# A change to a kernel

A Trainium2 kernel in raw Bass. Each change is traced through the code before it is run; then its result is given, and at the end why.

## The inputs

The reference program's inputs, by name, type and shape:

~~~text
x: float32 [8, 100, 512]
ctx_512: float32 [8, 361, 128]
L0_attn_w_qkv: float32 [1536, 512]
L0_attn_w_swiglu: float32 [4096, 512]
L0_attn_w_out: float32 [512, 2048]
L0_xattn_Wq: float32 [512, 512]
L0_xattn_Wkv_expand: float32 [1024, 128]
L0_xattn_Wout: float32 [512, 512]
L0_ffn_SU_ug: float32 [512]
L0_ffn_SU_dp: float32 [2048]
L0_ffn_Wscale_ug: float32 [4096]
L0_ffn_Wscale_dp: float32 [512]
L0_ffn_W_up: float32 [2048, 512]
L0_ffn_W_gate: float32 [2048, 512]
L0_ffn_W_down: float32 [512, 2048]
L1_attn_wq: float32 [512, 512]
L1_attn_wk: float32 [64, 512]
L1_attn_wv: float32 [64, 512]
L1_attn_wo: float32 [512, 512]
L1_attn_bq: float32 [512]
L1_attn_bk: float32 [64]
L1_attn_bv: float32 [64]
L1_xattn_Wq: float32 [2048, 512]
L1_xattn_w_kc_q: float32 [16, 128, 384]
L1_xattn_w_kc_kv: float32 [16, 128, 128]
L1_xattn_W_qr: float32 [16, 384, 64]
L1_xattn_W_kr: float32 [16, 128, 64]
L1_xattn_Wo: float32 [512, 2048]
L1_ffn_gate_w: float32 [512, 16]
L1_ffn_expert_bias: float32 [16]
L1_ffn_shared_gate_w: float32 [512, 256]
L1_ffn_shared_up_w: float32 [512, 256]
L1_ffn_shared_down_w: float32 [256, 512]
L1_ffn_experts_gate_up: float32 [16, 512, 512]
L1_ffn_experts_down: float32 [16, 256, 512]
L2_attn_W_qkv: float32 [1536, 512]
L2_attn_W_proj: float32 [512, 512]
L2_xattn_Wq: float32 [2048, 512]
L2_xattn_w_kc_q: float32 [16, 128, 384]
L2_xattn_w_kc_kv: float32 [16, 128, 128]
L2_xattn_W_qr: float32 [16, 384, 64]
L2_xattn_W_kr: float32 [16, 128, 64]
L2_xattn_Wo: float32 [512, 2048]
L2_ffn_A: float32 [8, 64, 512]
L2_ffn_B: float32 [8, 512, 64]
L2_ffn_Wr: float32 [8, 512]
L2_ffn_br: float32 [8]
L3_attn_wq: float32 [512, 512]
L3_attn_wk: float32 [512, 512]
L3_attn_wv: float32 [512, 512]
L3_attn_wo: float32 [512, 512]
L3_attn_bern_u: float32 [1, 16]
L3_xattn_Wq: float32 [512, 512]
L3_xattn_Wkv_expand: float32 [1024, 128]
L3_xattn_Wout: float32 [512, 512]
L3_ffn_gate_w: float32 [64, 512]
L3_ffn_gu_w: float32 [64, 256, 512]
L3_ffn_dp_w: float32 [64, 512, 128]
L3_ffn_sh_gate_w: float32 [128, 512]
L3_ffn_sh_up_w: float32 [128, 512]
L3_ffn_sh_down_w: float32 [512, 128]
L3_ffn_sh_gate1_w: float32 [1, 512]
~~~

## The kernel

This version passes the check below. Parts that the changes do not touch are left out, as marked.

~~~python
import numpy as np
import concourse.bass as bass
from concourse import mybir
ALU = mybir.AluOpType
ACT = mybir.ActivationFunctionType
F32 = mybir.dt.float32
U32 = mybir.dt.uint32
AX = mybir.AxisListType
NB, S, L, T, H2 = 8, 100, 361, 800, 400
SLOT, RING = 2048, 5
ARENA = 27200
NEG = -1.0e30
GATHERS, STORES = 10, 9
def fm(w):
    o, i = w.shape
    m = min(128, o)
    return w.reshape(o // m, m, i // 128, 128).transpose(3, 0, 2, 1).reshape(128, -1)
def tm(w):
    o, i = w.shape
    return w.T.reshape(i // 128, 128, o).transpose(1, 0, 2).reshape(128, -1)
def col(v):
    return v.reshape(-1, 128).T
def rows(v):
    return np.broadcast_to(v.reshape(1, -1), (128, v.size))
def hadamard(n):
    h = np.ones((1, 1), np.float32)
    while h.shape[0] < n:
        h = np.block([[h, h], [h, -h]])
    return h.astype(np.float32)
def swap_matrix(width):
    m = np.zeros((128, 128), np.float32)
    for p in range(128):
        m[p - p % width + (p % width + width // 2) % width, p] = 1.0
    return m
def rope32(pos, div):
    half = 16
    if div:
        inv = (np.float32(1.0) / np.float32(10000.0) ** (np.arange(0, 32, 2, dtype=np.float32) / np.float32(32))).astype(np.float32)
    else:
        inv = (np.float32(10000.0) ** (-np.arange(half, dtype=np.float32) / np.float32(half))).astype(np.float32)
    ang = (np.asarray(pos, np.float32)[None, :] * inv[:, None]).astype(np.float32)
    c, s = np.cos(ang), np.sin(ang)
    c = np.tile(np.concatenate([c, c], 0), (4, 1))
    s = np.tile(np.concatenate([-s, s], 0), (4, 1))
    return c.astype(np.float32), s.astype(np.float32)
def rope_mla(n, dim):
    inv = (np.float32(1.0) / np.float32(10000.0) ** (np.arange(0, dim, 2, dtype=np.float32) / np.float32(dim))).astype(np.float32)
    f = (np.arange(n, dtype=np.float32)[:, None] * inv[None, :]).astype(np.float32)
    return np.repeat(np.cos(f), 2, -1).T.astype(np.float32), np.repeat(np.sin(f), 2, -1).T.astype(np.float32)
# ... lines 50 to 56 stand in the diff
    c["ident"] = np.eye(128, dtype=np.float32)
    c["had"] = hadamard(128)
    c["nhad"] = -hadamard(128)
    c["swap32"] = swap_matrix(32)
    c["swap128"] = swap_matrix(128)
    c["cos1"], c["sin1"] = rope32(range(S), False)
    c["cos3"], c["sin3"] = rope32(range(S), True)
    co, si = rope_mla(L, 128)
    sg = np.where(np.arange(128) < 64, -1.0, 1.0).astype(np.float32)[:, None]
    c["cosk"], c["sink"] = co, si * sg
    co, si = rope_mla(S, 384)
    perm = q384()
    partner = (np.arange(384) + 192) % 384
    sign = np.where(partner < 192, -1.0, 1.0).astype(np.float32)[:, None]
    c["cosq"] = co[perm].reshape(3, 128, S).transpose(1, 0, 2).reshape(128, -1)
    c["sinq"] = (si[partner] * sign)[perm].reshape(3, 128, S).transpose(1, 0, 2).reshape(128, -1)
    cm = np.zeros((128, S), np.float32)
    cm[:S] = np.where(np.arange(S)[:, None] >= np.arange(S)[None, :], 0.0, NEG)
    c["causal"] = cm
    e = np.zeros((128, S), np.float32)
    e[S - 1] = 1.0
    c["lastrow"] = e
    c["iota"] = rows(np.arange(64, dtype=np.float32))
    sel = np.zeros((128, 4, 128), np.float32)
    for k in range(4):
        for p in range(128):
            sel[2 * k + p // 64, k, p] = 1.0
    c["sel8"] = sel.reshape(128, -1)
    c["tri"] = np.zeros((128, 64), np.float32)
    c["tri"][:64] = np.triu(np.ones((64, 64), np.float32), 1)
    c["thr"] = rows(128.0 * np.arange(7, dtype=np.float32))
    c["tiles"] = rows(np.arange(113, dtype=np.float32))
    c["slots"] = rows(np.arange(128, dtype=np.float32))
    c["lane"] = np.arange(128, dtype=np.float32)[:, None]
    c["token"] = np.arange(128, dtype=np.float32)[:, None] + 100 * np.arange(8, dtype=np.float32)[None, :]
    return c
def q384():
    b = np.arange(384).reshape(6, 64)
    return np.concatenate([np.concatenate([b[t], b[t + 3]]) for t in range(3)])
PARAMS = {
    "su": (4, lambda i: col(i["L0_ffn_SU_ug"])),
    "sud": (16, lambda i: col(i["L0_ffn_SU_dp"])),
    "wsu": (16, lambda i: col(i["L0_ffn_Wscale_ug"][:2048])),
    "wsg": (16, lambda i: col(i["L0_ffn_Wscale_ug"][2048:])),
    "wsd": (4, lambda i: col(i["L0_ffn_Wscale_dp"])),
    "bq": (4, lambda i: col(i["L1_attn_bq"])),
    "bk": (2, lambda i: col(np.tile(i["L1_attn_bk"].reshape(2, 1, 32), (1, 4, 1)).reshape(-1))),
    "bv": (64, lambda i: rows(i["L1_attn_bv"])),
    "g1w": (64, lambda i: tm(i["L1_ffn_gate_w"].T)),
    "g1b": (16, lambda i: rows(i["L1_ffn_expert_bias"])),
    "wr": (32, lambda i: tm(i["L2_ffn_Wr"])),
    "br": (8, lambda i: rows(i["L2_ffn_br"])),
    "bern": (16, lambda i: rows(i["L3_attn_bern_u"])),
    "g3w": (260, lambda i: tm(np.concatenate([i["L3_ffn_gate_w"], i["L3_ffn_sh_gate1_w"]]))),
}
def hs(h):
    return slice(H2 * h, H2 * h + H2)
def ss(b):
    return slice(S * b, S * b + S)
def bc(ap, shape, axis=1):
    return ap.unsqueeze(axis).to_broadcast(shape)
def v4(ap, a=4):
    return ap.rearrange("p (a b) -> p a b", a=a)
def pad_rows(parts):
    out = []
    for a in parts:
        b = np.zeros((128, a.shape[1]), np.float32)
# ... lines 124 to 193 left out
    def then_inc(self, sem, by):
        return self
    def wait_ge(self, sem, value):
        return self
# ... lines 198 to 229 left out
class Plan:
# ... lines 231 to 238 left out
        self.c, at = {}, 0
# ... lines 240 to 252 left out
        self.A = sb("A", ARENA)
        self.small = sb("small", 832)
        self.P = [en(nc.psum_tensor(f"P{i}", [128, 512], F32)) for i in range(8)]
# ... lines 256 to 280 left out
    def at(self, *item):
        return self.table.get(item)
# ... lines 283 to 287 left out
    def ps(self, *job):
        return self.P[self.bank_of.get(job, 0)]
# ... lines 290 to 304 left out
    def norm_of(self, c, Z, SQ=None, RS=None):
        c.Z = Z
        c.SQ = SQ if SQ is not None else self.ar(21600, 4, T)
        c.RS = RS if RS is not None else self.ar(24800, T)
# ... lines 309 to 350 left out
        c.before = [("o", n - 1, 3, 0)]
# ... lines 352 to 426 left out
    def moe_sub(self, n, pre, E, kk, nf, table):
# ... lines 428 to 432 left out
        if n == 5:
            c.SC, c.CB, c.MK, c.BI = self.ar(0, NB, E), self.ar(7800, NB, E + 1), self.ar(300, NB, E), self.ar(500, NB, E)
            c.MX, c.IX, c.IF, c.SS = self.ar(700, NB, 8), self.ar(800, NB, 8).bitcast(U32), self.ar(900, NB, 8), self.ar(1000, NB)
            c.router, c.width, c.bias = v4(self.c["g1w"]), E, None
        else:
            c.SC, c.CB, c.WK = self.ar(0, NB, E + 1), self.ar(600, NB, E + 1), self.ar(1200, NB, E)
            c.MX, c.SS, c.MK = self.ar(1800, NB, 8), self.ar(1950, NB), self.ar(2000, NB, E)
            c.router, c.width, c.bias = v4(self.c["g3w"]), E + 1, None
# ... lines 441 to 482 left out
    def sub8(self):
        c = Sub(8, "L2_ffn_")
        self.norm_of(c, self.ar(18400, 4, T))
        c.E, c.width, c.router, c.bias = 8, 8, v4(self.c["wr"]), self.c["br"]
# ... lines 487 to 504 left out
    def norms(self, c):
        return [[("norm_add", c, h), ("norm_centre", c, h), None, ("norm_scale", c, h)] for h in range(2)]
# ... lines 507 to 509 left out
    def l0_attn(self, c, tail):
# ... lines 511 to 529 left out
        for b in range(1, NB):
            side += [("prep", b), ("prep_turn", b - 1)]
        side.append(("prep_turn", NB - 1))
# ... lines 533 to 551 left out
    def values_steps(self, c):
        return [("vproj", c, b) for b in range(NB)]
# ... lines 554 to 585 left out
    def mla(self, c, tail):
        def made(h):
            if c.roped:
                return [("big", c, h, 0), ("big", c, h, 1), ("fold", c, h, 0), ("fold", c, h, 1)]
# ... lines 590 to 662 left out
    def moe(self, c, tail):
        yield from self.router_steps(c, tail)
        yield "choose", c
# ... lines 666 to 681 left out
        yield "listed", c
# ... lines 683 to 685 left out
        stages = ["fetch", None, None, "xturn", "up", None, "down", "give"]
# ... lines 687 to 722 left out
        self.at, self.ps = k.at, k.ps
# ... lines 724 to 726 left out
    def of(self, kind, *item):
        self.n += 1
        self.counts[kind] = self.counts.get(kind, 0) + 1
        sem = self.k.semaphore(f"{self.name}_{kind}")
        self.k.note((kind, *item), Event(sem, self.counts[kind], self.name, self.n))
        return sem, 1
    def wait_ge(self, event):
        if event is not None and self.reached.get(event.lane, 0) < event.n:
            self.reached[event.lane] = event.n
            self.e.wait_ge(event.sem, event.value)
# ... lines 737 to 742 left out
class TensorE(Lane):
    def steps(self):
        return {"begin": self.begin, "rms_sc": self.rms_sc, "proj": self.proj, "proj_in": self.proj, "glu": self.glu, "prep": self.prep,
                "prep_turn": self.prep_turn, "norm_centre": self.norm_centre, "norm_scale": self.norm_scale, "vproj": self.vproj,
                "rope": self.rope, "scores": self.scores, "shares": self.shares, "turn": self.turn, "values": self.values,
                "masks": self.masks, "wd_had": self.wd_had, "fglu": self.fglu, "pq": self.pq, "query": self.query, "plain": self.plain,
                "big": self.big, "fold": self.fold, "mscores": self.mscores, "mturn": self.mturn, "mvalues": self.mvalues,
                "latent": self.latent, "back": self.back, "router": self.router, "x_out": self.x_out, "shared": self.shared,
                "shared_down": self.shared_down, "ranks": self.ranks, "places": self.places, "by_token": self.by_token,
                "listed": self.listed, "indices": self.indices, "xturn": self.xturn, "up": self.up, "down": self.down,
# ... lines 753 to 779 left out
    def mean(self, SQ, h, *job):
        self.e.matmul(self.ps(*job)[:, 0:H2], self.c["mean"], SQ[:, 0, hs(h)], start=True, stop=True).then_inc(*self.of(*job))
    def rms_sc(self, c, w, h):
        self.take(("mean", "rms", w, h), ("std", "rms", w, h))
        self.wait_ge(self.at("consts"))
        self.wait_ge(self.at("sum", "rms", w, h))
        self.mean(c.SQ, h, "mean", "rms", w, h)
    def norm_centre(self, c, h):
        self.take(("mean", "mean", c.n, h), ("centred", c.n, h))
        self.wait_ge(self.at("sum", "mean", c.n, h))
        self.mean(c.SQ, h, "mean", "mean", c.n, h)
    def norm_scale(self, c, h):
        self.take(("mean", "var", c.n, h), ("std", "norm", c.n, h))
        self.wait_ge(self.at("sum", "var", c.n, h))
        self.mean(c.SQ, h, "mean", "var", c.n, h)
    def proj(self, p, m, h):
        P = self.take(("proj", p.name, m, h), ("ev", p.name, m, h))
# ... lines 797 to 819 left out
        P = self.take(("swap", "ctx", b), ("rsin", "ctx", b))
# ... lines 821 to 824 left out
    def prep_turn(self, b):
        P = self.take(("turn", "ctx", b), ("kt", b))
        ps = P[:, 0:384].rearrange("p (j d) -> p j d", j=3)
# ... lines 828 to 830 left out
    def vproj(self, c, b):
        P = self.take(("proj", "v", c.n, b), ("v", c.n, b))
# ... lines 833 to 840 left out
        P = self.take(("swap", c.n, w, m, h), ("rsin", c.n, w, m, h))
# ... lines 842 to 844 left out
    def scores(self, c, b):
        self.wait_ge(self.at(*c.q_done(b // 4)))
        self.wait_ge(self.at(*c.k_done(b // 4)))
        P = [self.take(("scores", c.n, b, j), ("masked", c.n, b, j)) for j in range(4)]
        for g in range(4):
            for j in range(4):
                rows = slice(32 * j, 32 * j + 32)
                i = self.e.matmul(P[j][0:S, c.nk * g:c.nk * g + c.nk], c.Q[rows, g, ss(b)],
                                  c.keys[rows, g * c.nt // 4, c.nk * b:c.nk * b + c.nk], start=True, stop=True)
# ... lines 854 to 868 left out
        P = self.take(("values", c.n, b), ("ot", c.n, b))
# ... lines 870 to 879 left out
        P = self.take(("proj", "wd", g, k), ("wd", g, k))
# ... lines 881 to 898 left out
        P = self.take(("fold", "pq", c.n, h), ("pq", c.n, h))
        ps = P[:, 0:384].rearrange("p (j d) -> p j d", j=3)
# ... lines 901 to 908 left out
        P = self.take(("proj", "mq", c.n, h, half), ("mq", c.n, h, half))
# ... lines 910 to 918 left out
        P = self.take(("fold", "m", c.n, h), ("mh", c.n, h))
# ... lines 920 to 928 left out
    def big(self, c, h, half):
        p = self.k.load(c.pre, "h", h)
        w = self.k.slot(p)[:, 512:896].rearrange("p (j c) -> p j c", j=3)
        for j in range(3):
            P = self.take(("fold", "big", c.n, h, half, j), ("qs", c.n, h, half, j))
            self.wait_ge(self.at("mq", c.n, h, half))
            self.e.matmul(P[:, 0:H2], w[:, j, :], c.QH[:, h % 2, hs(half)],
                          start=True, stop=True).then_inc(*self.of("fold", "big", c.n, h, half, j))
# ... lines 937 to 939 left out
        P = self.take(("fold", "qe", c.n, h, half), ("qe", c.n, h, half))
# ... lines 941 to 960 left out
        P = self.take(("values", c.n, g, b), ("ct", c.n, g, b))
# ... lines 962 to 981 left out
        P = self.take(("proj", "back", c.n, g, m, half), ("back", c.n, g, m, half))
# ... lines 983 to 989 left out
        P = self.take(("plan", "router", c.n, b), ("logits", c.n, b))
# ... lines 991 to 993 left out
        P = self.take(("turn", "xout", c.n, b), ("xt", c.n, b))
# ... lines 995 to 1010 left out
        P = self.take(("proj", "sdown", c.n, b), ("acc", c.n, b, -1))
# ... lines 1012 to 1017 left out
            q.free = p.free
    def ranks(self, c):
        for g in range(2):
            P = self.take(("turn", "mask", c.n, g), ("mask", c.n, g))
            self.wait_ge(self.at("chosen", c.n))
            self.turns([(P[0:c.E, ss(b)], c.MK[0:S, 4 * g + b, :]) for b in range(4)], S, "turn", "mask", c.n, g)
    def places(self, c):
        P = self.take(("plan", "tri", c.n), ("end", c.n))
        self.wait_ge(self.at("tiles_of", c.n))
        self.e.matmul(P[0:c.E, 0:1], self.c["tri"][0:c.E, 0:c.E], self.k.small[0:c.E, 8:9], start=True,
                      stop=True).then_inc(*self.of("plan", "tri", c.n))
    def by_token(self, c):
        per = min(512 // c.E, NB)
        for g in range(0, NB, per):
            P = self.take(("turn", "slots", c.n, g), ("slots", c.n, g))
            self.wait_ge(self.at("slot_of", c.n))
            self.turns([(P[0:S, c.E * b:c.E * b + c.E], c.RK[0:c.E, ss(g + b)]) for b in range(per)], c.E, "turn", "slots", c.n, g)
    def listed(self, c):
        P = self.take(("plan", "list", c.n), ("token_of", c.n))
        last = NB * c.kk - 1
        for n in range(last + 1):
            b, j = n // c.kk, n % c.kk
            self.wait_ge(self.at("place_hot", c.n, b))
            self.wait_ge(self.at("tile_hot", c.n, n))
            self.e.matmul(P[:, 0:c.NT], c.OB[0:S, b % 4, j, :], c.OA[0:S, n % 6, 0:c.NT], start=n == 0,
                          stop=n == last).then_inc(*self.of("plan", "list", c.n, n))
    def indices(self, c):
        P = self.take(("plan", "ends", c.n), ("ends", c.n))
        self.wait_ge(self.at("ended", c.n))
        self.e.matmul(P[:, 0:c.NO], self.c["mean"][0:c.E, :], c.CM[0:c.E, 0:c.NO], start=True, stop=True).then_inc(*self.of("plan", "ends", c.n))
    def xturn(self, c, i):
        P = self.take(("turn", "x", c.n, i), ("xf", c.n, i))
        self.wait_ge(self.at("got_x", c.n, i))
        self.turns([(P[:, 128 * k:128 * k + 128], c.XG[:, i % 4, 128 * k:128 * k + 128]) for k in range(4)], 128, "turn", "x", c.n, i)
    def up(self, c, i):
        w = c.places()[i % c.R][0][:, 0:1024 * c.nf].rearrange("p (m k c) -> p m k c", m=2 * c.nf, k=4)
        xf = v4(c.XF[:, i % 2, :])
        P = self.take(("proj", "eup", c.n, i), ("eglu", c.n, i))
        self.wait_ge(self.at("xf", c.n, i))
        self.wait_ge(self.at("got_w", c.n, i))
        for m in range(2 * c.nf):
            for k in range(4):
                ins = self.e.matmul(P[:, 128 * m:128 * m + 128], w[:, m, k, :], xf[:, k, :], start=k == 0, stop=k == 3)
        ins.then_inc(*self.of("proj", "eup", c.n, i))
    def down(self, c, i):
        w = c.places()[i % c.R][0][:, 1024 * c.nf:1536 * c.nf].rearrange("p (f n) -> p f n", f=c.nf)
        P = self.take(("proj", "edown", c.n, i), ("y", c.n, i))
        self.wait_ge(self.at("eglu", c.n, i))
        self.chain(P[:, :], [(c.HI[:, i % 2, 128 * f:128 * f + 128], w[:, f, :]) for f in range(c.nf)], "proj", "edown", c.n, i)
    def combine(self, c, b):
        P = self.take(("turn", "acc", c.n, b), ("z", c.n, b))
        ps = v4(P[:, 0:4 * S])
        self.wait_ge(self.at("col", c.n, 2 * c.kk - 2 + b // 4))
        self.turns([(ps[:, k, :], c.ACC[0:S, b, 128 * k:128 * k + 128]) for k in range(4)], S, "turn", "acc", c.n, b)
    def gates(self, c):
        for b in range(NB):
            P = self.take(("turn", "gate", b), ("gt", b))
            self.wait_ge(self.at("gate", c.n))
            self.turns([(P[0:8, 0:S], c.OH[0:S, b, :])], S, "turn", "gate", b)
    def masks(self, c, m, h):
        P = self.take(("plan", "gb", m, h), ("masked", 8, m, h))
        self.wait_ge(self.at("gt", 4 * h + 3))
        self.e.matmul(P[:, 0:H2], v4(self.c["sel8"])[0:8, m, :], c.GT[0:8, hs(h)], start=True,
                      stop=True).then_inc(*self.of("plan", "gb", m, h))
# ... lines 1082 to 1088 stand in the diff
                "shared": self.shared, "shared_down": self.shared_down, "gates_out": self.gates_out, "xturn": self.xturn,
                "up": self.up, "down": self.down, "gates": self.gates}
    def begin_at(self, e):
        super().begin_at(e)
        self.stores = 0
    def begin(self, c):
        if c.n < 2:
            self.wait_ge(self.at("consts2" if c.n else "consts"))
    def copy(self, out, in_, *item):
        self.e.activation(out, in_, ACT.Copy).then_inc(*self.of(*item))
    def rms_sq(self, c, w, h):
        if w == "x":
            self.wait_ge(self.at("x", -1, h))
        else:
            for m in range(4):
                self.wait_ge(self.at("ev", ("qkv", "qk".index(w)), m, h))
        self.e.activation(c.SQ[:, :, hs(h)], c.rms[w][0][:, :, hs(h)], ACT.Square).then_inc(*self.of("sq", "rms", w, h))
    def rms_sc(self, c, w, h):
        self.wait_ge(self.at("mean", "rms", w, h))
        P = self.ps("mean", "rms", w, h)
        RS = c.RX if w == "x" else c.RS
        self.e.activation(RS[:, hs(h)], P[:, 0:H2], ACT.Sqrt, bias=self.c["eps"][:, 0:1]).then_inc(*self.of("std", "rms", w, h))
        if w == "x":
            return
        D = c.rms[w][1][:, :, hs(h)]
        self.wait_ge(self.at("xn", w, h))
        self.e.activation(D, D, ACT.Exp if w == "k" else ACT.Sigmoid).then_inc(*self.of("act", w, h))
# ... lines 1116 to 1125 stand in the diff
        for item in p.clear(h):
            self.wait_ge(self.at(*item))
        self.wait_ge(self.at("proj", p.name, m, h))
        P, out = self.ps("proj", p.name, m, h)[:, 0:H2], p.out(m, h)
        if p.finish in ("bk", "bq"):
            i = self.e.activation(out, P, ACT.Identity, bias=self.c[p.finish][:, m:m + 1])
        elif p.finish == "scale512":
            i = self.e.activation(out, P, ACT.Copy, scale=float(np.float32(1.0) / np.sqrt(np.float32(512))))
        else:
            i = self.e.activation(out, P, ACT.Copy)
        i.then_inc(*self.of("ev", p.name, m, h))
    def glu(self, c, g, m, h):
        n = glu_turn(g, m, h)
        if n >= 2:
            self.wait_ge(self.at("glu", *glu_item(n - 2)))
        self.wait_ge(self.at("proj", "gate", g, m, h))
        P = self.ps("proj", "gate", g, m, h)
        self.e.activation(c.G[:, n % 2, :], P[:, 0:H2], ACT.Silu).then_inc(*self.of("silu", g, m, h))
    def prep_turn(self, b):
        ps = self.ps("turn", "ctx", b)[:, 0:384].rearrange("p (j d) -> p j d", j=3)
        self.wait_ge(self.at("turn", "ctx", b))
        self.e.activation(self.k.kt[:, b, 0:2, :], ps[:, 0:2, :], ACT.Copy)
        self.copy(self.k.kt[0:L - 256, b, 2, :], ps[0:L - 256, 2, :], "kt", b)
    def vproj(self, c, b):
        if c.vbias is None:
            self.wait_ge(self.at("proj", "v", c.n, b))
            self.copy(c.V[0:c.nk, b, :, :], self.ps("proj", "v", c.n, b)[0:c.nk, 0:c.vn].rearrange("p (a b) -> p a b", b=32), "v", c.n, b)
    def exps(self, c, b):
        e, m = c.E[b % 4], c.M[b % 6]
        scale = float(np.float32(1.0) / np.sqrt(np.float32(32)))
        self.wait_ge(self.at("max", c.n, b))
        for h in range(16):
            i = self.e.activation(e[0:S, h, 0:c.nk], e[0:S, h, 0:c.nk], ACT.Exp, scale=scale, bias=m[0:S, h:h + 1],
                                  accum_out=m[0:S, 16 + h:17 + h])
        i.then_inc(*self.of("exps", c.n, b))
    def turn(self, c, b):
        for g in (1, 3):
            self.wait_ge(self.at("turn", c.n, b, g))
            if b >= 2:
                self.wait_ge(self.at("values", c.n, b - 2))
            self.copy(c.PT[b % 2][0:c.nk, 4 * g:4 * g + 4, :], v4(self.ps("turn", c.n, b, g)[0:c.nk, 0:4 * S]), "pt", c.n, b, g)
    def values(self, c, b):
        self.wait_ge(self.at("values", c.n, b))
        self.copy(c.OT[:, :, ss(b)], v4(self.ps("values", c.n, b)[:, 0:4 * S]), "ot", c.n, b)
    def wd_had(self, c, g, k):
        if k % 2:
            self.wait_ge(self.at("proj", "wd", g, k))
            if g < 2:
                self.wait_ge(self.at("x", 1, 1))
            self.copy(c.B1[:, 4 * g + k, :], self.ps("proj", "wd", g, k)[:, :], "wd", g, k)
    def fglu(self, c, f, h):
        n = 2 * f + h
        G = self.k.small[:, 32:832].rearrange("p (a t) -> p a t", a=2)
        if n >= 2:
            self.wait_ge(self.at("fglu", f - 1, h))
        self.wait_ge(self.at("proj", "fgate", f, h))
        P = self.ps("proj", "fgate", f, h)
        self.e.activation(G[:, n % 2, :], P[:, 0:H2], ACT.Silu, scale=self.c["wsg"][:, f:f + 1]).then_inc(*self.of("fsilu", f, h))
    def pq(self, c, h):
        self.wait_ge(self.at("fold", "pq", c.n, h))
        if h >= 2:
            self.wait_ge(self.at("fold", "qe" if c.roped else "m", c.n, h - 2, *([1] if c.roped else [])))
        self.copy(c.PQ[:, h % 2, :], self.ps("fold", "pq", c.n, h)[:, 0:384], "pq", c.n, h)
    def query(self, c, h, half):
# ... lines 1190 to 1194 left out
    def mscores(self, c, g, b):
        pm = v4(c.Pm[:, b % 2, :])
        m = self.k.small[:, 64 * (b % 2):64 * (b % 2) + 64]
        for i in range(4):
            self.wait_ge(self.at("mmax", c.n, g, b, i))
            self.e.activation(pm[0:S, i, :], self.ps("scores", c.n, g, b, i)[0:S, 0:L], ACT.Exp, bias=m[0:S, i:i + 1],
# ... lines 1201 to 1216 left out
    def choose(self, c):
# ... lines 1218 to 1274 left out
class VectorE(Lane):
    def steps(self):
        return {"begin": self.begin, "rms_sq": self.rms_sq, "rms_sc": self.rms_sc, "proj": self.proj, "proj_out": self.proj,
                "glu": self.glu, "prep": self.prep, "masks": self.masks, "total": self.total, "weigh": self.weigh, "gated": self.gated, "norm_add": self.norm_add,
                "norm_centre": self.norm_centre, "norm_scale": self.norm_scale, "vproj": self.vproj, "rope": self.rope,
                "scores": self.scores, "shares": self.shares, "turn": self.turn, "wd_had": self.wd_had, "signs": self.signs,
                "butterfly": self.butterfly, "fglu": self.fglu, "plain": self.plain, "big": self.big, "mscores": self.mscores,
                "mturn": self.mturn, "latent": self.latent, "back": self.back, "router": self.router, "choose": self.choose,
                "weigh_choice": self.weigh_choice, "shared_down": self.shared_down, "ranks": self.ranks,
                "places": self.places, "by_token": self.by_token, "listed": self.listed, "indices": self.indices,
# ... lines 1285 to 1289 left out
    def sums(self, SQ, src, h, *item):
        self.e.tensor_tensor(SQ[:, 0:2, hs(h)], src[:, 0:2, hs(h)], src[:, 2:4, hs(h)], ALU.add).then_inc(*self.of("pair", *item))
        self.wait_ge(self.at("pair", *item))
        self.e.tensor_tensor(SQ[:, 0, hs(h)], SQ[:, 0, hs(h)], SQ[:, 1, hs(h)], ALU.add).then_inc(*self.of("sum", *item))
    def inverse(self, RS, h, *item):
        self.e.reciprocal(RS[:, hs(h)], RS[:, hs(h)]).then_inc(*self.of("inverse", *item))
        self.wait_ge(self.at("inverse", *item))
    def rms_sq(self, c, w, h):
        self.wait_ge(self.at("sq", "rms", w, h))
        self.sums(c.SQ, c.SQ, h, "rms", w, h)
    def rms_sc(self, c, w, h):
        self.wait_ge(self.at("std", "rms", w, h))
        self.inverse(c.RX if w == "x" else c.RS, h, "rms", w, h)
# ... lines 1303 to 1305 left out
        self.e.tensor_tensor(dst[:, :, hs(h)], src[:, :, hs(h)], bc(c.RS[:, hs(h)], [128, 4, H2]), ALU.mult).then_inc(*self.of("xn", w, h))
    def proj(self, p, m, h):
# ... lines 1308 to 1310 left out
        P, out = self.ps("proj", p.name, m, h)[:, 0:H2], p.out(m, h)
# ... lines 1312 to 1318 left out
        elif p.finish == "down":
            self.wait_ge(self.at("wd_scale",))
            i = self.e.scalar_tensor_tensor(out=out, in0=P, scalar=self.k.small[:, 16 + m:17 + m], in1=x, op0=ALU.mult, op1=ALU.add)
        elif p.finish == "scaled":
            self.wait_ge(self.at("inverse", "rms", "x", h))
            i = self.e.tensor_tensor(out, P, p.base[:, hs(h)], ALU.mult)
        i.then_inc(*self.of("ev", p.name, m, h))
    def scan(self, out, src, *item):
        self.e.tensor_tensor_scan(out, self.c["restart"], src, 0.0, ALU.mult, ALU.add).then_inc(*self.of("scan", *item))
    def total(self, c, h, i):
        kv = c.KV[:, i, hs(h)]
        self.wait_ge(self.at("act", "k", h))
        self.scan(kv, c.K[:, i, hs(h)], "k", h, i)
        self.wait_ge(self.at("scan", "k", h, i))
        self.e.tensor_scalar(kv, kv, 1e-6, None, ALU.add).then_inc(*self.of("safe", h, i))
        self.wait_ge(self.at("safe", h, i))
        self.e.reciprocal(kv, kv).then_inc(*self.of("inverse", "k", h, i))
    def weigh(self, c, h):
        V, K, KV = (a[:, :, hs(h)] for a in (c.V, c.K, c.KV))
        for m in range(4):
            self.wait_ge(self.at("ev", ("qkv", 2), m, h))
        self.wait_ge(self.at("act", "k", h))
        self.e.tensor_tensor(V, V, K, ALU.mult).then_inc(*self.of("weighed", h))
        self.wait_ge(self.at("weighed", h))
        for i in range(4):
            self.scan(c.V[:, i, hs(h)], c.V[:, i, hs(h)], "v", h, i)
        self.wait_ge(self.at("inverse", "k", h, 3))
        self.wait_ge(self.at("scan", "v", h, 3))
        self.e.tensor_tensor(V, V, KV, ALU.mult).then_inc(*self.of("averaged", h))
    def gated(self, c, h):
        self.wait_ge(self.at("averaged", h))
        self.wait_ge(self.at("act", "q", h))
        self.wait_ge(self.at("proj", ("qkv", 0), 3, h))
        self.e.tensor_tensor(c.XN[:, :, hs(h)], c.V[:, :, hs(h)], c.Q[:, :, hs(h)], ALU.mult).then_inc(*self.of("gated", h))
    def glu(self, c, g, m, h):
        n = glu_turn(g, m, h)
        self.wait_ge(self.at("silu", g, m, h))
        P = self.ps("proj", "up", g, m, h)
        self.e.tensor_tensor(c.H[:, 2 * g + m, hs(h)], P[:, 0:H2], c.G[:, n % 2, :], ALU.mult).then_inc(*self.of("glu", g, m, h))
    def prep(self, b):
        CF, tmp = self.k.ar(17000, NB, L), self.k.ar(17000 + NB * L, 2, L)
        kf = self.k.kf[:, b, :]
        self.wait_ge(self.at("consts2"))
        self.wait_ge(self.at("swap", "ctx", b))
        self.e.tensor_tensor(tmp[:, b % 2, :], self.ps("swap", "ctx", b)[:, 0:L], self.c["sink"], ALU.mult).then_inc(*self.of("rsin", "ctx", b))
        self.e.tensor_tensor(kf, CF[:, b, :], self.c["cosk"], ALU.mult).then_inc(*self.of("rcos", "ctx", b))
        self.wait_ge(self.at("rcos", "ctx", b))
        self.e.tensor_tensor(kf, kf, tmp[:, b % 2, :], ALU.add).then_inc(*self.of("kf", b))
    def norm_add(self, c, h):
        for item in c.ahead:
            self.wait_ge(self.at(*item))
        self.wait_ge(self.z_ready(c, h))
        self.sums(c.SQ, c.Z, h, "mean", c.n, h)
    def z_ready(self, c, h):
        if c.n in (4, 7):
            return self.at("back", c.n, 3, 3, h)
        if c.n in (5, 11):
            return self.at("z", c.n, 4 * h + 3)
        return self.at("ev", ("o", c.n), 3, h)
    def norm_centre(self, c, h):
        Z = c.Z[:, :, hs(h)]
        self.wait_ge(self.at("mean", "mean", c.n, h))
        P = self.ps("mean", "mean", c.n, h)
        self.e.tensor_tensor(Z, Z, bc(P[:, 0:H2], [128, 4, H2]), ALU.subtract).then_inc(*self.of("centred", c.n, h))
        self.wait_ge(self.at("sq", "norm", c.n, h))
# ... lines 1384 to 1390 stand in the diff
            self.wait_ge(self.at("proj", "v", c.n, b))
            by_head = lambda a: a[0:c.nk, 0:c.vn].rearrange("p (a b) -> p a b", b=32)
            self.e.tensor_tensor(c.V[0:c.nk, b, :, :], by_head(self.ps("proj", "v", c.n, b)), by_head(c.vbias),
                                 ALU.add).then_inc(*self.of("v", c.n, b))
    def rope(self, c, w, m, h):
        A, cos, sin = c.rope[w]
        s4, t4 = v4(A[:, m, hs(h)]), v4(c.tmp[:, hs(m % 2)])
        self.wait_ge(self.at("swap", c.n, w, m, h))
        p4 = v4(self.ps("swap", c.n, w, m, h)[:, 0:H2])
        self.e.tensor_tensor(t4, p4, bc(self.c[sin], [128, 4, S]), ALU.mult).then_inc(*self.of("rsin", c.n, w, m, h))
        self.e.tensor_tensor(s4, s4, bc(self.c[cos], [128, 4, S]), ALU.mult).then_inc(*self.of("rcos", c.n, w, m, h))
        self.wait_ge(self.at("rcos", c.n, w, m, h))
        self.e.tensor_tensor(s4, s4, t4, ALU.add).then_inc(*self.of("rope", c.n, w, m, h))
    def scores(self, c, b):
        e, m = c.E[b % 4], c.M[b % 6]
        if b >= 4:
            self.wait_ge(self.at("turn", c.n, b - 4, 3))
        for g in range(4):
            o, ps = e.rearrange("p (i g) k -> p g i k", g=4)[0:S, g], v4(self.ps("scores", c.n, b, g)[0:S, 0:4 * c.nk])
            self.wait_ge(self.at("scores", c.n, b, g))
            if c.mask is None:
                i = self.e.tensor_copy(o, ps)
            else:
                i = self.e.tensor_tensor(o, ps, bc(c.mask[0:S, 0:c.nk], [S, 4, c.nk]), ALU.add)
            i.then_inc(*self.of("masked", c.n, b, g))
        self.wait_ge(self.at("masked", c.n, b, 3))
        self.e.tensor_reduce(m[0:S, 0:16], e[0:S, :, 0:c.nk], AX.X, ALU.max, negate=True).then_inc(*self.of("top", c.n, b))
        self.wait_ge(self.at("top", c.n, b))
        scale = float(np.float32(1.0) / np.sqrt(np.float32(32)))
        self.e.tensor_scalar(m[0:S, 0:16], m[0:S, 0:16], scale, None, ALU.mult).then_inc(*self.of("max", c.n, b))
    def shares(self, c, b):
        e, m = c.E[b % 4], c.M[b % 6]
        self.wait_ge(self.at("exps", c.n, b))
        self.e.reciprocal(m[0:S, 80:96], m[0:S, 16:32]).then_inc(*self.of("inverse", "heads", c.n, b))
        self.wait_ge(self.at("inverse", "heads", c.n, b))
        if c.special:
            self.bernoulli(c, b, e, m)
        v = e[0:S, :, 0:c.nk]
        self.e.tensor_tensor(v, v, bc(m[0:S, 80:96], [S, 16, c.nk], 2), ALU.mult).then_inc(*self.of("shares", c.n, b))
    def bernoulli(self, c, b, e, m):
        a, r, w, u = (m[0:S, i:i + 16] for i in (48, 32, 80, 64))
        edge = e[0:S, :, c.SB]
        mark = lambda n: self.of("bern_step", n, b)
        after = lambda n: self.wait_ge(self.at("bern_step", n, b))
        self.e.tensor_reduce(r, e[0:S, :, c.SB + 1:c.NK], AX.X, ALU.add).then_inc(*mark(0))
        after(0)
        self.e.tensor_tensor(a, r, w, ALU.mult).then_inc(*mark(1))
        after(1)
        self.e.tensor_scalar(a, a, 1.0 / 49, 1e-6, ALU.mult, ALU.add).then_inc(*mark(2))
        after(2)
        self.e.reciprocal(a, a).then_inc(*mark(3))
        after(3)
        self.e.tensor_tensor(a, a, w, ALU.mult).then_inc(*mark(4))
        after(4)
        self.e.tensor_tensor(a, a, edge, ALU.mult).then_inc(*mark(5))
        after(5)
        self.e.tensor_scalar(a, a, 0.0, 1.0, ALU.max, ALU.min).then_inc(*mark(6))
        after(6)
        self.e.tensor_tensor(a, self.c["bern"][0:S, :], a, ALU.is_lt).then_inc(*self.of("bern", b))
        self.wait_ge(self.at("plan", "last", b))
        P = self.ps("plan", "last", b)
        self.e.scalar_tensor_tensor(out=u, in0=P[0:S, 0:16], scalar=1.0 / 50, in1=r, op0=ALU.mult, op1=ALU.mult).then_inc(*self.of("vadd", b))
        self.wait_ge(self.at("vadd", b))
        self.e.tensor_tensor(edge, edge, u, ALU.add).then_inc(*mark(7))
# ... lines 1455 to 1475 left out
    def butterfly(self, c):
# ... lines 1477 to 1493 left out
        self.e.tensor_scalar(sm[:, 16:20], self.c["wsd"], float(np.float32(1.0) / np.sqrt(np.float32(2048))), None,
# ... lines 1495 to 1501 left out
        P = self.ps("proj", "fup", f, h)
# ... lines 1503 to 1511 left out
    def big(self, c, h, half):
        qb = c.QB[:, half, :].rearrange("p (s j t) -> p s j t", s=2, j=3)
        for j in range(3):
            qc, qs, ps = v4(qb[:, 0, j, :]), v4(qb[:, 1, j, :]), v4(self.ps("fold", "big", c.n, h, half, j)[:, 0:H2])
            cos, sin = (bc(self.c[n][:, S * j:S * j + S], [128, 4, S]) for n in ("cosq", "sinq"))
            lo, hi = slice(0, 64), slice(64, 128)
            self.wait_ge(self.at("fold", "big", c.n, h, half, j))
# ... lines 1519 to 1523 left out
    def mscores(self, c, g, b):
# ... lines 1525 to 1533 left out
        self.e.reciprocal(m[0:S, 8:12], m[0:S, 4:8]).then_inc(*self.of("inverse", "mla", c.n, g, b))
        self.wait_ge(self.at("inverse", "mla", c.n, g, b))
# ... lines 1536 to 1556 left out
    def router(self, c, b):
        ps, out = self.ps("plan", "router", c.n, b)[0:S, 0:c.width], c.SC[0:S, b, 0:c.width]
        self.wait_ge(self.at("plan", "router", c.n, b))
        if c.bias is None:
            i = self.e.tensor_copy(out, ps)
        else:
            i = self.e.tensor_tensor(out, ps, c.bias[0:S, :], ALU.add)
# ... lines 1564 to 1571 left out
    def choose(self, c):
        E, n = c.E, c.n
        mark = lambda s: self.of("choice", n, s)
        after = lambda s: self.wait_ge(self.at("choice", n, s))
        cb = c.CB[0:S, :, 0:E]
        if n == 5:
# ... lines 1578 to 1584 left out
            self.e.tensor_tensor(cb, iota, c.IF[0:S, :, 0:1].to_broadcast([S, NB, E]), ALU.is_equal)
            self.e.tensor_tensor(c.MK[0:S], iota, c.IF[0:S, :, 1:2].to_broadcast([S, NB, E]), ALU.is_equal).then_inc(*mark("two"))
# ... lines 1587 to 1597 left out
    def weigh_choice(self, c):
        E, n = c.E, c.n
        mark = lambda s: self.of("choice", n, s)
        after = lambda s: self.wait_ge(self.at("choice", n, s))
# ... lines 1602 to 1616 left out
        self.e.reciprocal(c.SS[0:S], c.SS[0:S]).then_inc(*mark("inverse"))
        after("inverse")
# ... lines 1619 to 1634 left out
        mark, after = self.marks(c)
# ... lines 1636 to 1646 left out
        mark, after = self.marks(c)
# ... lines 1648 to 1651 left out
        P = self.ps("plan", "tri", n)
# ... lines 1653 to 1665 left out
    def by_token(self, c):
        E, n, kk = c.E, c.n, c.kk
        mark, after = self.marks(c)
        per = min(512 // E, NB)
        some = lambda a: a[0:S, :, 0:kk]
        self.e.scalar_tensor_tensor(out=some(c.DV), in0=bc(self.c["token"][0:S, :], [S, NB, kk], 2), scalar=float(kk),
                                    in1=bc(self.c["slots"][0:S, 1:kk + 1], [S, NB, kk]), op0=ALU.mult, op1=ALU.add).then_inc(*mark("rows"))
# ... lines 1673 to 1690 left out
    def listed(self, c):
        n, kk, NT = c.n, c.kk, c.NT
        mark, after = self.marks(c)
# ... lines 1694 to 1700 left out
    def indices(self, c):
        n, kk = c.n, c.kk
        mark, after = self.marks(c)
        self.wait_ge(self.at("plan", "list", n, NB * kk - 1))
        P = self.ps("plan", "list", n)[:, 0:c.NT]
# ... lines 1706 to 1717 left out
        self.e.tensor_copy(c.WI, c.WF).then_inc(*self.of("rows", n))
    def xturn(self, c, i):
        n, (d, expert) = c.n, c.seq[i]
        mark, after = self.marks(c)
        gates, out = c.XG[:, i % 4, 512:512 + c.E], c.GW[:, i % 8:i % 8 + 1]
        self.wait_ge(self.at("got_x", n, i))
        if i >= 8:
            self.wait_ge(self.at("y", n, i - 8))
        if expert is not None:
            self.e.tensor_copy(out, gates[:, expert:expert + 1]).then_inc(*self.of("gate", n, i))
            return
        t = c.TM[:, i % 2, :]
        if i >= 2:
            self.wait_ge(self.at("gate", n, i - 2))
        self.e.scalar_tensor_tensor(out=t, in0=self.c["iota"][:, 0:c.E], scalar=c.EV[:, d:d + 1], in1=gates, op0=ALU.is_equal,
                                    op1=ALU.mult).then_inc(*mark(("of", i)))
        after(("of", i))
        self.e.tensor_reduce(out, t, AX.X, ALU.add).then_inc(*self.of("gate", n, i))
    def up(self, c, i):
        n = 128 * c.nf
        self.wait_ge(self.at("esilu", c.n, i))
        if i >= 2:
            self.wait_ge(self.at("proj", "edown", c.n, i - 2))
        self.e.tensor_tensor(c.HI[:, i % 2, 0:n], self.ps("proj", "eup", c.n, i)[:, n:2 * n], c.G[:, i % 2, 0:n],
                             ALU.mult).then_inc(*self.of("eglu", c.n, i))
    def column(self, c, u):
        h = u % 2
        a = c.ACC[0:S, 4 * h:4 * h + 4, :]
        for part in range(2):
            self.wait_ge(self.at("got_y", c.n, u, part))
        if u < 2:
            for b in range(4 * h, 4 * h + 4):
                self.wait_ge(self.at("acc", c.n, b, -1))
        else:
            self.wait_ge(self.at("col", c.n, u - 2))
        self.e.tensor_tensor(a, a, c.YJ[u % len(c.YJ)][0:S], ALU.add).then_inc(*self.of("col", c.n, u))
    def combine(self, c, b):
        self.wait_ge(self.at("turn", "acc", c.n, b))
        self.e.tensor_tensor(c.Z[:, :, ss(b)], v4(self.ps("turn", "acc", c.n, b)[:, 0:4 * S]), self.k.x[:, :, ss(b)],
                             ALU.add).then_inc(*self.of("z", c.n, b))
    def masks(self, c, m, h):
        self.wait_ge(self.at("ev", ("A", 8), m, h))
        self.wait_ge(self.at("plan", "gb", m, h))
        a = c.Hh[:, m, hs(h)]
        self.e.tensor_tensor(a, a, self.ps("plan", "gb", m, h)[:, 0:H2], ALU.mult).then_inc(*self.of("masked", 8, m, h))
    def gates(self, c):
        n = c.n
        mark = lambda s: self.of("choice", n, s)
        after = lambda s: self.wait_ge(self.at("choice", n, s))
        self.wait_ge(self.at("logits", n, NB - 1))
        self.e.tensor_reduce(c.NM[0:S], c.SC[0:S], AX.X, ALU.max).then_inc(*mark("max"))
        after("max")
        self.e.tensor_tensor(c.SC[0:S], c.SC[0:S], bc(c.NM[0:S], [S, NB, 8], 2), ALU.subtract).then_inc(*self.of("shifted", n))
        self.wait_ge(self.at("act", "scores", n))
        self.e.tensor_reduce(c.SS[0:S], c.PR[0:S], AX.X, ALU.add).then_inc(*mark("sum"))
        after("sum")
        self.e.reciprocal(c.SS[0:S], c.SS[0:S]).then_inc(*mark("inverse"))
        after("inverse")
        self.e.tensor_tensor(c.PR[0:S], c.PR[0:S], bc(c.SS[0:S], [S, NB, 8], 2), ALU.mult).then_inc(*mark("probs"))
        after("probs")
        for b in range(NB):
            self.best(c, c.PR, b, 8)
        self.wait_ge(self.at("where_f", n, NB - 1))
        self.e.tensor_tensor(c.OH[0:S], bc(self.c["iota"][0:S, 0:8], [S, NB, 8]), c.IF[0:S, :, 0:1].to_broadcast([S, NB, 8]),
                             ALU.is_equal).then_inc(*mark("is"))
        after("is")
        self.e.tensor_tensor(c.OH[0:S], c.OH[0:S], c.MX[0:S, :, 0:1].to_broadcast([S, NB, 8]), ALU.mult).then_inc(*mark("of"))
        after("of")
        self.e.tensor_scalar(c.OH[0:S], c.OH[0:S], 1.0 / 64, None, ALU.mult).then_inc(*self.of("gate", n))
# ... lines 1787 to 1796 stand in the diff
    def pick_x(self, c, h):
        self.wait_ge(self.at("x", c.n - 1, h))
        bs = slice(4 * h, 4 * h + 4)
        for i in range(4):
            self.e.tensor_copy(c.XK[:, i, bs, 0:c.SB], c.xs[:, i, bs, 0:c.SB])
            self.e.tensor_copy(c.XK[:, i, bs, c.SB:c.NK], c.xs[:, i, bs, 50:S]).then_inc(*self.of("xk", i, h))
    def pick_k(self, c, h):
        self.wait_ge(self.at("rope", c.n, "k", 3, h))
        bs = slice(4 * h, 4 * h + 4)
        for i in range(4):
            self.e.tensor_copy(c.KS[:, i, bs, 0:c.SB], c.ks[:, i, bs, 0:c.SB])
            self.e.tensor_copy(c.KS[:, i, bs, c.SB:c.NK], c.ks[:, i, bs, 50:S]).then_inc(*self.of("ks", i, h))
    def big(self, c, h, half):
        qb = c.QB[:, half, :].rearrange("p (s j t) -> p s j t", s=2, j=3)
        for j in range(3):
            qc, qs = v4(qb[:, 0, j, :]), v4(qb[:, 1, j, :])
            self.wait_ge(self.at("qs", c.n, h, half, j))
            self.e.tensor_tensor(qc, qc, qs, ALU.add).then_inc(*self.of("roped", c.n, h, half, j))
    def rows(self, out, at_out, in_, at_in, bound, *item):
        n, self.gathers = self.gathers, self.gathers + 1
        lane = f"gather{n % GATHERS}"
        sem = self.k.semaphore(lane)
        if n >= GATHERS:
            self.wait_ge(Event(sem, 16 * (n // GATHERS), lane, n // GATHERS))
        by = lambda a: a if a is None else bass.IndirectOffsetOnAxis(ap=a, axis=0)
        self.e.indirect_dma_start(out, by(at_out), in_, by(at_in), bounds_check=bound, oob_is_err=False).then_inc(sem, 16)
        self.k.note(item, Event(sem, 16 * (n // GATHERS + 1), lane, n // GATHERS + 1))
    def choose(self, c):
        self.wait_ge(self.at("x", c.n - 1, 1))
        self.e.memset(c.XG[:, :, :], 0.0).then_inc(*self.of("empty_x", c.n))
    def listed(self, c):
        self.wait_ge(self.at("place_f", c.n))
        for b in range(NB):
            if b >= 4:
                self.wait_ge(self.at("plan", "list", c.n, c.kk * (b - 3) - 1))
            for j in range(c.kk):
                i = self.e.tensor_scalar(c.OB[0:S, b % 4, j, :], self.c["slots"][0:S, :], c.FP[0:S, b, j:j + 1], None, ALU.is_equal)
            i.then_inc(*self.of("place_hot", c.n, b))
    def fetch(self, c, i):
        n, (d, expert) = c.n, c.seq[i]
        if i == 0:
            self.wait_ge(self.at("rows", n))
            self.wait_ge(self.at("indices", n))
            self.wait_ge(self.at("empty_x", n))
            for b in range(NB):
                self.wait_ge(self.at("x_stored", n, b))
            self.wait_ge(self.at("gates_stored", n))
        if expert is None:
            self.wait_ge(self.at("proj", "edown", n, i - c.R))
            self.rows(c.places()[i % c.R][0], None, c.table, c.WI[:, d:d + 1], 128 * c.E - 1, "got_w", n, i)
        if i >= 4:
            self.wait_ge(self.at("turn", "x", n, i - 4))
            self.wait_ge(self.at("gate", n, i - 4))
        self.rows(c.XG[:, i % 4, :], None, c.XD[:, :], c.TI[:, d:d + 1], T - 1, "got_x", n, i)
    def give(self, c, i):
        d = c.seq[i][0]
        self.wait_ge(self.at("y", c.n, i))
        self.rows(c.YD[:, :], c.YI[:, d:d + 1], c.Y[:, i % c.Y.shape[1], :], None, T * c.kk - 1, "given", c.n, i)
class SyncE(Lane):
    def begin_at(self, e):
        super().begin_at(e)
        self.at_w, self.issued = 0, {}
    def dma(self, lane, out, in_, *item):
        n = self.issued[lane] = self.issued.get(lane, 0) + 1
# ... lines 1861 to 1863 left out
    def experts(self, c):
# ... lines 1865 to 1874 left out
        for u in range(2 * c.kk):
# ... lines 1876 to 1881 left out
            for part, rows in enumerate((slice(0, 96), slice(96, S))):
                self.dma(f"given{u % 3}_{part}", c.YJ[u % len(c.YJ)][rows], by_column[j, rows, 4 * h:4 * h + 4, :], "got_y", c.n, u, part)
# ... lines 1884 to 1960 left out
~~~

## The check

Each version is built for the chip and then run in the instruction-level simulator with its race detector on. The run must end, and the outputs must be finite and agree with the reference within bounds. A version can fail by a data race, a semaphore race, a deadlock, NaN or inf, wrong values, a read of memory that it has not written, or a refusal by the build. The simulator fills memory that was never written with NaN and refuses most reads of bytes that still belong to an earlier tile. The race detector takes semaphore waits and drains, with what follows from them, as order. Queue order serves between TensorE's matmuls and transposes, except in the row-tile case below; on another engine it does not order a compute instruction's write after an earlier compute instruction's read, whatever the distance. It also counts as data races, when nothing orders them, two engines on one PSUM bank and 32-partition quadrant, reads included; two matmuls from different row tiles of one tiling mode into one bank and quadrant; and two Pool instructions in which different Q7 cores both read or both write the same 16 partitions, the cores being counted from each operand's start partition. A wait on an engine's compute instruction covers its earlier compute instructions. Most reads of SBUF or PSUM bytes last written under another tensor's name are refused, padding included.

## Change 1, to the kernel above

~~~diff
--- before.py
+++ after.py
@@ -50,7 +50,7 @@
 def shape_constants():
     c = {}
     c["mean"] = np.full((128, 128), 1.0 / 512, np.float32)
-    c["eps"] = rows(np.array([1.1920929e-07, 1e-05, 0.0, 1.0], np.float32))
+    c["eps"] = rows(np.array([1.1920929e-07, 1e-05, -0.5, 1.0], np.float32))
     m = np.ones((128, H2), np.float32)
     m[:, ::S] = 0.0
     c["restart"] = m
@@ -1082,7 +1082,7 @@
 class ScalarE(Lane):
     def steps(self):
         return {"begin": self.begin, "rms_sq": self.rms_sq, "rms_sc": self.rms_sc, "proj": self.proj, "glu": self.glu,
-                "prep_turn": self.prep_turn, "norm_centre": self.norm_centre, "norm_scale": self.norm_scale, "vproj": self.vproj,
+                "prep_turn": self.prep_turn, "norm_centre": self.norm_centre, "vproj": self.vproj,
                 "exps": self.exps, "turn": self.turn, "values": self.values, "wd_had": self.wd_had, "fglu": self.fglu,
                 "pq": self.pq, "query": self.query, "fold": self.fold, "mscores": self.mscores, "mturn": self.mturn,
                 "mvalues": self.mvalues, "latent": self.latent, "choose": self.choose, "weigh_choice": self.weigh_choice, "x_out": self.x_out,
@@ -1116,10 +1116,6 @@
     def norm_centre(self, c, h):
         self.wait_ge(self.at("centred", c.n, h))
         self.e.activation(c.SQ[:, :, hs(h)], c.Z[:, :, hs(h)], ACT.Square).then_inc(*self.of("sq", "norm", c.n, h))
-    def norm_scale(self, c, h):
-        self.wait_ge(self.at("mean", "var", c.n, h))
-        P = self.ps("mean", "var", c.n, h)
-        self.e.activation(c.RS[:, hs(h)], P[:, 0:H2], ACT.Sqrt, bias=self.c["eps"][:, 1:2]).then_inc(*self.of("std", "norm", c.n, h))
     def proj(self, p, m, h):
         if p.by(m, h) != "act":
             return
@@ -1384,7 +1380,6 @@
         self.sums(c.SQ, c.SQ, h, "var", c.n, h)
     def norm_scale(self, c, h):
         self.wait_ge(self.at("std", "norm", c.n, h))
-        self.inverse(c.RS, h, "norm", c.n, h)
         self.e.tensor_tensor(self.k.x[:, :, hs(h)], c.Z[:, :, hs(h)], bc(c.RS[:, hs(h)], [128, 4, H2]), ALU.mult).then_inc(*self.of("x", c.n, h))
     def vproj(self, c, b):
         if c.vbias is not None:
@@ -1787,10 +1782,14 @@
 class GpSimdE(Lane):
     def steps(self):
         return {"begin": self.begin, "pick_x": self.pick_x, "pick_k": self.pick_k,
-                "choose": self.choose, "listed": self.listed, "big": self.big, "fetch": self.fetch, "give": self.give}
+                "norm_scale": self.norm_scale, "choose": self.choose, "listed": self.listed, "big": self.big, "fetch": self.fetch, "give": self.give}
     def begin_at(self, e):
         super().begin_at(e)
         self.gathers = 0
+    def norm_scale(self, c, h):
+        self.wait_ge(self.at("mean", "var", c.n, h))
+        P = self.ps("mean", "var", c.n, h)
+        self.e.tensor_tensor(c.RS[:, hs(h)], c.SQ[:, 0, hs(h)], c.SQ[:, 1, hs(h)], ALU.pow).then_inc(*self.of("std", "norm", c.n, h))
     def begin(self, c):
         if c.n == 1:
             self.wait_ge(self.at("consts2"))
~~~

### Trace

1. The hunks, in order.
 - `c["eps"]` column 2 goes from 0.0 to -0.5. It is a host constant.
 - ScalarE's step table loses `norm_scale`.
 - ScalarE's method is removed. It waited on ("mean","var",n,h), read the PSUM mean, wrote `c.RS` and signalled ("std","norm",n,h).
 - VectorE's `norm_scale` loses `self.inverse(c.RS, ...)`, meaning the reciprocal and its wait.
 - GpSimdE gains `norm_scale`. It waits on ("mean","var"), reads `c.SQ[:, 0]` and `c.SQ[:, 1]`, writes `c.RS` with `ALU.pow`, and signals ("std","norm").

2. Operands first. RS and SQ default to `self.ar(24800, T)` and `self.ar(21600, 4, T)`, both in arena A, which is SBUF. `P = self.ps("mean","var",...)` is assigned but is not an operand, so GpSimd does not touch PSUM; the Trainium skill's PSUM page says such an access is impossible. Each operand is [128, 400] F32, and h=0 takes columns 0:400, h=1 columns 400:800. Whether Pool accepts `ALU.pow` in a two-tensor form is something the Trainium skill does not say.

3. Does the event chain still close? TensorE does `self.take(("mean","var",n,h), ("std","norm",n,h))`, then waits on ("sum","var",n,h), then runs `mean`. Pool waits on that matmul and produces std. VectorE waits on std and multiplies into x. There is one producer of std per (n,h) and no return edge from x to the matmul. No cycle appears.

4. Is the Pool write of RS ordered after VectorE's earlier RS reads? VectorE's `sum` for ("var",n,h) comes after its previous norm or rms multiplies on that queue. TensorE waits on this sum, Pool waits on TensorE, and a wait on an instruction covers its earlier ones. The printed chain orders the write.

5. Are the SQ reads ordered after their writers? `sums(c.SQ, c.SQ, h, "var", ...)` writes rows 0:2 as "pair", waits, then writes row 0 as "sum". Pool is behind both through the matmul. The TensorE read and the Pool read do not conflict. Later writers of those bytes that follow x are behind std as well. Some arena users are left out and cannot be checked.

6. The PSUM bank: its next taker waits on std, which now follows the mean matmul through Pool. Nothing reads the result any more, so no bank conflict comes from a read of it.

7. Which numbers lie in SQ when Pool reads it? ScalarE wrote Z² to all four rows. With q0..q3 the squares, the first add makes row 0 = q0+q2 and row 1 = q1+q3. The second makes row 0 = q0+q1+q2+q3. The cross-partition mean exists only in PSUM: `mean` multiplies by 1/512 over 128 partitions and writes `self.ps(*job)`.

8. Does anything copy that mean to SQ row 0, or -0.5 to row 1? VectorE's `norm_centre` ends with `sums`, its `norm_scale` starts with the std wait, and Pool's method has only the pow. No line does either. `eps[:, 2:3]` is not named in the new instruction. So RS = (q0+q1+q2+q3)^(q1+q3), per partition, with no epsilon and no inverse root.

9. Numbers by hand. With four squares of 1, RS = 4^2 = 16, where about 1 was due. With values of 3, RS = 36^18, about 1e28. A first norm on unit-sized data has 128*800 = 102400 such positions, and tails with sums near 25 give huge factors. The base and exponent are sums of squares, so a NaN from a negative base does not arise; growth is the danger.

10. Follow to the next sublayer: `self.k.x = Z*RS` carries entries of tens up to very large. After the next residual add and centring, a typical Z of 16 gives row 0 = 1024 and row 1 = 512, and 1024^512 is about 1e1541, far above the fp32 maximum near 3e38. RS is then inf. Squares of x near 1e28 also overflow in `ACT.Square`, and inf minus an inf mean in `norm_centre` gives NaN. Norms run in every sublayer, so nothing later restores the scale.

11. Could it stay merely finite and wrong? That needs Z below about 1 throughout: 0.04^0.02 is near 1, and x would stay unnormalised. The input scale is not printed. Residual streams of unit size make the overflow of step 10 the expected course.

12. Weighing. Wrong RS values are certain on every schedule. The printed waits give no race or cycle; an unseen arena writer and Pool's acceptance of pow remain minor doubts. Since the exponent is a sum of squares and is applied again at every norm, the forecast is overflow to inf, then NaN, before any finite comparison, with finite wrong values as the second choice.

Verdict before the run: it produces NaN or inf (chance of passing: 2 in 100).

### Result

The version produced NaN or inf.

~~~text
NonfiniteError: A has 182332 nonfinite elements, 89.029296875%
~~~

## Trying a fix

Steps 7 and 8 found it: the pow reads partial square sums, never the mean or -0.5, and step 10's overflow gives A's 182332 nonfinite elements (89.03%). ScalarE must carry mean plus epsilon from PSUM into `c.RS`; Pool then raises it to an immediate -0.5.

~~~diff
--- before.py
+++ after.py
@@ -51,5 +51,5 @@
     c = {}
     c["mean"] = np.full((128, 128), 1.0 / 512, np.float32)
-    c["eps"] = rows(np.array([1.1920929e-07, 1e-05, -0.5, 1.0], np.float32))
+    c["eps"] = rows(np.array([1.1920929e-07, 1e-05, 0.0, 1.0], np.float32))
     m = np.ones((128, H2), np.float32)
     m[:, ::S] = 0.0
@@ -1083,5 +1083,5 @@
     def steps(self):
         return {"begin": self.begin, "rms_sq": self.rms_sq, "rms_sc": self.rms_sc, "proj": self.proj, "glu": self.glu,
-                "prep_turn": self.prep_turn, "norm_centre": self.norm_centre, "vproj": self.vproj,
+                "prep_turn": self.prep_turn, "norm_centre": self.norm_centre, "norm_scale": self.norm_scale, "vproj": self.vproj,
                 "exps": self.exps, "turn": self.turn, "values": self.values, "wd_had": self.wd_had, "fglu": self.fglu,
                 "pq": self.pq, "query": self.query, "fold": self.fold, "mscores": self.mscores, "mturn": self.mturn,
@@ -1117,4 +1117,8 @@
         self.wait_ge(self.at("centred", c.n, h))
         self.e.activation(c.SQ[:, :, hs(h)], c.Z[:, :, hs(h)], ACT.Square).then_inc(*self.of("sq", "norm", c.n, h))
+    def norm_scale(self, c, h):
+        self.wait_ge(self.at("mean", "var", c.n, h))
+        P = self.ps("mean", "var", c.n, h)
+        self.e.activation(c.RS[:, hs(h)], P[:, 0:H2], ACT.Identity, bias=self.c["eps"][:, 1:2]).then_inc(*self.of("std", "var", c.n, h))
     def proj(self, p, m, h):
         if p.by(m, h) != "act":
@@ -1788,7 +1792,6 @@
         self.gathers = 0
     def norm_scale(self, c, h):
-        self.wait_ge(self.at("mean", "var", c.n, h))
-        P = self.ps("mean", "var", c.n, h)
-        self.e.tensor_tensor(c.RS[:, hs(h)], c.SQ[:, 0, hs(h)], c.SQ[:, 1, hs(h)], ALU.pow).then_inc(*self.of("std", "norm", c.n, h))
+        self.wait_ge(self.at("std", "var", c.n, h))
+        self.e.tensor_scalar(c.RS[:, hs(h)], c.RS[:, hs(h)], -0.5, None, ALU.pow).then_inc(*self.of("std", "norm", c.n, h))
     def begin(self, c):
         if c.n == 1:
~~~

RS becomes (mean + 1e-05)^-0.5. The chain TensorE, ScalarE, Pool, VectorE orders every RS access, and the bank's next taker still follows ScalarE's read. ScalarE's existing `std` semaphore serves the new event. Column 2 returns to 0.0 because left-out code likely uses it as a zero and the immediate replaces it. The remaining risks are Pool's pow with an immediate and unseen arena users. Chance of passing: 87 in 100.

The patched version was refused by the build.

~~~text
AssertionError: tensor_scalar on nc.gpsimd: op0=pow and op1=bypass must each be one of bypass, add, subtract, mult, max, min, is_equal, is_gt, is_ge, is_le, is_lt, the Pool engine's TENSOR_SCALAR op set (neuron-cc: NCC_IXCG966 "Instruction engine check failed (Pool)"; a bit-vector op pair is a Vector-engine-only form there, NCC_IBIR766). not_equal and the bit-vector ops run on nc.vector.tensor_scalar; divide, pow, mod and abs_max on neither engine's tensor_scalar
  line 1939, in build: @block.gpsimd
  line 1941, in _: pool.walk(e)
  line 742, in walk: steps[name](*args)
  line 1795, in norm_scale: self.e.tensor_scalar(c.RS[:, hs(h)], c.RS[:, hs(h)], -0.5, None, ALU.pow).then_inc(*self.of("std", "norm", c.n, h))
~~~

### A second try, on top of the first

The first cause is not refuted, since no value was computed; its patch fell short, because the build refused the new `tensor_scalar`. The message says that pow belongs to neither engine's `tensor_scalar`: for Pool the list is bypass, add, subtract, mult, max, min and the comparisons except not_equal. Line 1795, in `norm_scale`, is that instruction. The version before it was built and run with pow in a `tensor_tensor`, so that form passes the build and only its operands were wrong. The repair must therefore give the exponent as a second tensor. Row 1 of `c.SQ` serves: `sums` last reads it for ("sum", "var"), which the matmul, ScalarE and then Pool wait for, and the matmul reads row 0 only. Pool fills that row with -0.5, waits for the fill, then raises `c.RS`.

~~~diff
--- before.py
+++ after.py
@@ -1793,5 +1793,7 @@
     def norm_scale(self, c, h):
         self.wait_ge(self.at("std", "var", c.n, h))
-        self.e.tensor_scalar(c.RS[:, hs(h)], c.RS[:, hs(h)], -0.5, None, ALU.pow).then_inc(*self.of("std", "norm", c.n, h))
+        self.e.memset(c.SQ[:, 1, hs(h)], -0.5).then_inc(*self.of("std", "fill", c.n, h))
+        self.wait_ge(self.at("std", "fill", c.n, h))
+        self.e.tensor_tensor(c.RS[:, hs(h)], c.RS[:, hs(h)], c.SQ[:, 1, hs(h)], ALU.pow).then_inc(*self.of("std", "norm", c.n, h))
     def begin(self, c):
         if c.n == 1:
~~~

The build has already taken pow as a Pool `tensor_tensor` and `memset` on Pool, so the refusal should go. RS is then (mean + 1e-05)^-0.5. The fill shares Pool's `std` semaphore, whose increments follow one another on that engine, and its wait orders fill before pow. The printed next writers of SQ follow std or x. What remains is an arena user in left-out lines or a rounding difference. Chance of passing: 86 in 100.

The patched version passed the check.

The run confirms that ScalarE's mean plus epsilon, raised by Pool's two-tensor pow to a filled -0.5, cures the wrong arithmetic; the patched version was not run on a chip. It gives up the -0.5 in `c["eps"]`, whose return to 0.0 rested on a guess at left-out lines and was not tested alone. For each half of each norm it brings back a ScalarE step with its wait, which the change had removed, and adds a `memset` and a wait on Pool. Some engine that reads PSUM has to carry the mean out for Pool; it need not be ScalarE, as the first try says, since VectorE reads PSUM too. The reciprocal stays off VectorE.

## Why change 1 failed

A norm's factor comes out right only if the reduced mean, the epsilon and the exponent all reach the instructions that compute it, as operands or through the function that they apply. Before the change ScalarE read the mean from PSUM, added `eps[:, 1:2]` and took the root, and `inverse` did the rest. The refused try adds a rule: the build takes pow on Pool in `tensor_tensor`, and refuses it in `tensor_scalar`, by its message on VectorE as well. A chip would be harmed too: the code's formula is wrong on any machine, though no chip run is shown.

The trace in hindsight. The forecast was right. Steps 7 and 8 decided it. The size of the data in steps 9 to 11 and the norm that overflows first in step 10 were estimates, and the message does not name the norm. The result rules out the finite course of step 11. The failing run had already shown that the build and simulator take `ALU.pow` in Pool's two-tensor form, the doubt of step 2, and the patched version confirms it with the right operands. The left-out arena users of step 5 were not decisive.

To carry over. When a normalisation step moves to another engine, write the value of each new operand as a formula, and check that the reduced mean, the epsilon and the constant exponent actually reach the instruction; an assigned but unused `P` and a changed constant column that no printed line reads are signs to follow up, not proof.
